# Full hand-synchronised transformer layer in one kernel: layer norm, windowed multi-query attention with rotary embedding, top-4 routed experts by block gather, and shared experts

A Trainium2 kernel in raw Bass, reviewed for correctness before it was run.

## The reference

~~~python
import numpy as np
import jax
import jax.numpy as jnp
def _softmax(x, axis=-1):
    return jax.nn.softmax(x, axis=axis)
def _gelu(x):
    return jax.nn.gelu(x, approximate=True)
def _silu(x):
    return jax.nn.silu(x)
def _sigmoid(x):
    return jax.nn.sigmoid(x)
def _layernorm(x, axis=-1, eps=1e-05):
    m = jnp.mean(x, axis=axis, keepdims=True)
    v = jnp.var(x, axis=axis, keepdims=True)
    return (x - m) / jnp.sqrt(v + eps)
def _scatter_add(tgt, idx, src, axis=0):
    return tgt.at[idx].add(src)
def _segment_sum(src, seg, n):
    return jax.ops.segment_sum(src, seg, n)
kernel_name = 'mk_prb_d1_jaxref_r8_b8db9f'
def setup_inputs(seed: int=0):
    np.random.seed(seed)
    _w = jnp.asarray
    def _L0_attn_setup():
        import jax, jax.numpy as jnp
        import numpy as np
        WIDTH = 256
        NUM_HEADS = 16
        HEAD_DIM = WIDTH // NUM_HEADS
        ROPE_DIMS = HEAD_DIM // 2
        WINDOW = 64
        ROPE_BASE = 10000.0
        NEG_INF = -1000000000.0
        def apply_rope(x, dims, offset=0, base=ROPE_BASE):
            L = x.shape[2]
            half = dims // 2
            pos = (offset + jnp.arange(L)).astype(x.dtype)
            inv_freq = jnp.exp(-jnp.log(jnp.asarray(base, x.dtype)) * (jnp.arange(0, dims, 2).astype(x.dtype) / dims))
            theta = pos[:, None] * inv_freq[None, :]
            cos = jnp.cos(theta)[None, None]
            sin = jnp.sin(theta)[None, None]
            x1 = x[..., :half]
            x2 = x[..., half:dims]
            rest = x[..., dims:]
            rx1 = x1 * cos - x2 * sin
            rx2 = x1 * sin + x2 * cos
            return jnp.concatenate([rx1, rx2, rest], axis=-1)
        key = jax.random.key(seed)
        ks = jax.random.split(key, 6)
        B, L, D, hd = (2, 256, WIDTH, HEAD_DIM)
        x = jax.random.normal(ks[0], (B, L, D), dtype=jnp.float32)
        Wq = jax.random.normal(ks[1], (D, D), dtype=jnp.float32) * 0.02
        Wk = jax.random.normal(ks[2], (D, hd), dtype=jnp.float32) * 0.02
        Wv = jax.random.normal(ks[3], (D, hd), dtype=jnp.float32) * 0.02
        Wo = jax.random.normal(ks[4], (D, D), dtype=jnp.float32) * 0.02
        bo = jax.random.normal(ks[5], (D,), dtype=jnp.float32) * 0.02
        return {'x': x, 'Wq': Wq, 'Wk': Wk, 'Wv': Wv, 'Wo': Wo, 'bo': bo}
    _L0_attn_in = _L0_attn_setup()
    def _L0_ffn_setup():
        import jax, jax.numpy as jnp
        import numpy as np
        B, T, D = (2, 128, 256)
        E, F, K = (64, 64, 4)
        S, HS = (2, 64 * 4)
        key = jax.random.key(seed)
        ks = jax.random.split(key, 9)
        s = 0.02
        f32 = jnp.float32
        return {'x': jax.random.normal(ks[0], (B, T, D), f32), 'router_w': jax.random.normal(ks[1], (D, E), f32) * s, 'router_bias': jnp.zeros((E,), f32), 'wg': jax.random.normal(ks[2], (E, D, F), f32) * s, 'wu': jax.random.normal(ks[3], (E, D, F), f32) * s, 'wd': jax.random.normal(ks[4], (E, F, D), f32) * s, 'swg': jax.random.normal(ks[5], (S, D, HS), f32) * s, 'swu': jax.random.normal(ks[6], (S, D, HS), f32) * s, 'swd': jax.random.normal(ks[7], (S, HS, D), f32) * s}
    _L0_ffn_in = _L0_ffn_setup()
    _d = {'L0_attn_x': _L0_attn_in['x'], 'L0_attn_Wq': _L0_attn_in['Wq'], 'L0_attn_Wk': _L0_attn_in['Wk'], 'L0_attn_Wv': _L0_attn_in['Wv'], 'L0_attn_Wo': _L0_attn_in['Wo'], 'L0_attn_bo': _L0_attn_in['bo'], 'L0_ffn_router_w': _L0_ffn_in['router_w'], 'L0_ffn_router_bias': _L0_ffn_in['router_bias'], 'L0_ffn_wg': _L0_ffn_in['wg'], 'L0_ffn_wu': _L0_ffn_in['wu'], 'L0_ffn_wd': _L0_ffn_in['wd'], 'L0_ffn_swg': _L0_ffn_in['swg'], 'L0_ffn_swu': _L0_ffn_in['swu'], 'L0_ffn_swd': _L0_ffn_in['swd']}
    _x0 = _d['L0_attn_x']
    _d['L0_attn_x'] = jax.random.normal(jax.random.fold_in(jax.random.key(seed), 1), (4, 512, 256), dtype=_x0.dtype)
    del _x0
    return _d
def reference(L0_attn_x, L0_attn_Wq, L0_attn_Wk, L0_attn_Wv, L0_attn_Wo, L0_attn_bo, L0_ffn_router_w, L0_ffn_router_bias, L0_ffn_wg, L0_ffn_wu, L0_ffn_wd, L0_ffn_swg, L0_ffn_swu, L0_ffn_swd):
    def _L0_attn_ref(x, Wq, Wk, Wv, Wo, bo):
        import jax, jax.numpy as jnp
        import numpy as np
        WIDTH = 256
        NUM_HEADS = 16
        HEAD_DIM = WIDTH // NUM_HEADS
        ROPE_DIMS = HEAD_DIM // 2
        WINDOW = 64
        ROPE_BASE = 10000.0
        NEG_INF = -1000000000.0
        def apply_rope(x, dims, offset=0, base=ROPE_BASE):
            L = x.shape[2]
            half = dims // 2
            pos = (offset + jnp.arange(L)).astype(x.dtype)
            inv_freq = jnp.exp(-jnp.log(jnp.asarray(base, x.dtype)) * (jnp.arange(0, dims, 2).astype(x.dtype) / dims))
            theta = pos[:, None] * inv_freq[None, :]
            cos = jnp.cos(theta)[None, None]
            sin = jnp.sin(theta)[None, None]
            x1 = x[..., :half]
            x2 = x[..., half:dims]
            rest = x[..., dims:]
            rx1 = x1 * cos - x2 * sin
            rx2 = x1 * sin + x2 * cos
            return jnp.concatenate([rx1, rx2, rest], axis=-1)
        B, L, D = x.shape
        H, hd = (NUM_HEADS, HEAD_DIM)
        scale = hd ** (-0.5)
        q = (x @ Wq).reshape(B, L, H, hd).transpose(0, 2, 1, 3)
        k = (x @ Wk).reshape(B, L, 1, hd).transpose(0, 2, 1, 3)
        v = (x @ Wv).reshape(B, L, 1, hd).transpose(0, 2, 1, 3)
        q = apply_rope(q, ROPE_DIMS)
        k = apply_rope(k, ROPE_DIMS)
        i = jnp.arange(L)[:, None]
        j = jnp.arange(L)[None, :]
        allowed = (i - j >= 0) & (i - j < WINDOW)
        mask = jnp.where(allowed, 0.0, NEG_INF).astype(x.dtype)
        scores = jnp.einsum('bhqd,bkd->bhqk', q, k[:, 0]) * scale
        scores = scores + mask[None, None]
        attn = jax.nn.softmax(scores, axis=-1)
        out = jnp.einsum('bhqk,bkd->bhqd', attn, v[:, 0])
        out = out.transpose(0, 2, 1, 3).reshape(B, L, D)
        return out @ Wo + bo
    def _L0_ffn_ref(x, router_w, router_bias, wg, wu, wd, swg, swu, swd):
        import jax, jax.numpy as jnp
        import numpy as np
        B, T, D = (2, 128, 256)
        E, F, K = (64, 64, 4)
        S, HS = (2, 64 * 4)
        b, t, d = x.shape
        flat = x.reshape(b * t, d)
        n = flat.shape[0]
        logits = flat @ router_w
        scores = jax.nn.softmax(logits, axis=-1)
        _, topk_idx = jax.lax.top_k(logits + router_bias, K)
        topk_scores = jnp.take_along_axis(scores, topk_idx, axis=-1)
        topk_scores = topk_scores / topk_scores.sum(axis=-1, keepdims=True)
        comb = jnp.zeros((n, E), dtype=flat.dtype).at[jnp.arange(n)[:, None], topk_idx].set(topk_scores)
        g = jax.nn.silu(jnp.einsum('nd,edf->nef', flat, wg))
        u = jnp.einsum('nd,edf->nef', flat, wu)
        routed = jnp.einsum('ne,nef,efd->nd', comb, g * u, wd)
        sg = jax.nn.silu(jnp.einsum('nd,sdh->nsh', flat, swg))
        su = jnp.einsum('nd,sdh->nsh', flat, swu)
        shared = jnp.einsum('nsh,shd->nd', sg * su, swd)
        return (routed + shared).reshape(b, t, d)
    x = L0_attn_x
    xn = _layernorm(x, axis=-1)
    x = x + _L0_attn_ref(xn, L0_attn_Wq, L0_attn_Wk, L0_attn_Wv, L0_attn_Wo, L0_attn_bo) + _L0_ffn_ref(xn, L0_ffn_router_w, L0_ffn_router_bias, L0_ffn_wg, L0_ffn_wu, L0_ffn_wd, L0_ffn_swg, L0_ffn_swu, L0_ffn_swd)
    return x
_drawn_inputs = setup_inputs
def setup_inputs(seed=0):
    import zlib
    import numpy as np
    out = dict(_drawn_inputs(seed))
    spreads = {'L0_ffn_router_bias': (0.0, 0.8)}
    factors = {'L0_attn_Wq': 8.0,
     'L0_attn_Wk': 8.0,
     'L0_attn_Wv': 3.671,
     'L0_attn_Wo': 3.648,
     'L0_attn_bo': 45.002,
     'L0_ffn_router_w': 8.0,
     'L0_ffn_wg': 8.0,
     'L0_ffn_wu': 8.0,
     'L0_ffn_wd': 8.0,
     'L0_ffn_swg': 8.0,
     'L0_ffn_swu': 8.0,
     'L0_ffn_swd': 8.0}
    for name, (base, spread) in spreads.items():
        noise = np.random.default_rng([zlib.crc32(name.encode()), seed]).standard_normal(out[name].shape)
        drawn = base * np.exp(spread * noise) if base else spread * noise
        out[name] = jnp.asarray(drawn.astype(out[name].dtype))
    for name, factor in factors.items():
        out[name] = (out[name] * factor).astype(out[name].dtype)
    return out
~~~

## The kernel

A first version; none has passed the check yet.

The kernel computes x + attention + mixture-of-experts for 2048 tokens in a single program with hand-placed semaphores. Tokens are sorted into at most 127 expert blocks of 128 rows by one-hot matmuls. Each block is gathered from DRAM, run through its expert's weights with a register-held offset, and stored to `y_d` in block order, from which each token's rows are gathered by position. Attention scores use a high/low float32r split with the row maximum folded in as an extra contraction row. SBUF regions and all eight PSUM banks are reused across phases to keep every expert weight resident.

~~~python
from contextlib import ExitStack
import numpy as np
import concourse.bass as bass
from concourse import mybir
B, L, D = 4, 512, 256
H, HD = 16, 16
ROT = HD // 4
WINDOW = 64
ROPE_BASE = 10000.0
MASKED = -1.0e9
E, F, TOPK = 64, 64, 4
S, HS = 2, 256
P = 128
NT = B * L // P
TPB = L // P
NC = D // P
QB = P // WINDOW
NBLK = (NT * P * TOPK - E) // P + E
NQK = (H + 1) * HD
NPROJ = NQK + HD + E
FC = S * HS // P
SPLIT = 64
MAXROW = 3 * HD
EPS = 1e-5
def layout_constants():
    import ml_dtypes
    pos = np.arange(L, dtype=np.float32)
    inv = np.exp(-np.log(np.float32(ROPE_BASE)) * (np.arange(0, 2 * ROT, 2).astype(np.float32) / np.float32(2 * ROT))).astype(np.float32)
    theta = (pos[:, None] * inv[None, :]).astype(np.float32)
    part = np.arange(P)
    rows = lambda a: np.ascontiguousarray(a.reshape(TPB, P, ROT).transpose(1, 0, 2).reshape(P, TPB * ROT))
    f32 = {
        "ident": np.eye(P),
        "cos": rows(np.cos(theta)),
        "sin": rows(np.sin(theta)),
        "experts": np.tile(np.arange(E), (P, 1)),
        "token": part[:, None] + P * np.arange(NT)[None, :],
        "row": part[:, None],
        "half": (part // F)[:, None],
    }
    q, j = part % WINDOW, np.arange(P)
    band = (j[None, :] > q[:, None]) & (j[None, :] <= q[:, None] + WINDOW)
    first = band & (j[None, :] >= WINDOW)
    top = (part < WINDOW)[:, None]
    cost = lambda ok: np.where(ok, 0.0, MASKED)
    b16 = {
        "identb": np.eye(P),
        "mask": cost(band),
        "mask_first": cost(first),
        "maskT": np.where(top, cost(band), 0.0),
        "maskT_first": np.where(top, cost(first), 0.0),
        "spread": np.tile(np.where(top, np.eye(P)[:, :WINDOW], 0.0), (1, H // 2)),
        "before": (part[:, None] < part[None, :]),
        "ones": np.ones((P, P)),
        "ramp": np.tile(np.arange(P), (P, 1)),
    }
    pack = lambda d, t: ({n: (a.shape[1]) for n, a in d.items()}, np.concatenate([np.asarray(a, np.float32) for a in d.values()], 1).astype(t))
    return pack(f32, np.float32), pack(b16, ml_dtypes.bfloat16)
def build(nc, x, Wq, Wk, Wv, Wo, bo, router_w, router_bias, wg, wu, wd, swg, swu, swd, c32, c16, w32, w16, out):
    f32, f32r, bf16, f16 = mybir.dt.float32, mybir.dt.float32r, mybir.dt.bfloat16, mybir.dt.float16
    i32, u32 = mybir.dt.int32, mybir.dt.uint32
    ALU, ACT, AX = mybir.AluOpType, mybir.ActivationFunctionType, mybir.AxisListType
    pe, dve, act, pool, sp = nc.tensor, nc.vector, nc.scalar, nc.gpsimd, nc.sync
    ctx = ExitStack()
    sems, count, at, seen = {}, {}, {}, {}
    def did(ins, step, item=None, by=1):
        if step not in sems:
            sems[step], count[step] = ctx.enter_context(nc.semaphore("s_" + step)), 0
        ins.then_inc(sems[step], by)
        count[step] += by
        at[step, item] = count[step]
        return ins
    def need(eng, step, item=None):
        v = at[step, item]
        if seen.get((eng.engine, step), 0) < v:
            seen[eng.engine, step] = v
            eng.wait_ge(sems[step], v)
    def landed(ins, step, item=None):
        return did(ins, step, item, 16)
    def sb(name, shape, dt=f32):
        return ctx.enter_context(nc.sbuf_tensor(name, shape, dt))
    bank = [ctx.enter_context(nc.psum_tensor(f"bank{i}", [P, 512], f32)) for i in range(8)]
    cf, cb = sb("cf", [P, c32.shape[1]]), sb("cb", [P, c16.shape[1]], bf16)
    wproj = sb("wproj", [P, NC, NPROJ])
    wsh = sb("wsh", [P, NC, 2, S, HS])
    wshd = sb("wshd", [P, FC, D])
    wo_sb = sb("wo_sb", [P, NC, D])
    wgu = sb("wgu", [P, E * 2 * NC * F])
    wdn = sb("wdn", [P, E // 2 * D])
    xnT = sb("xnT", [P, NC, NT * P])
    aT = sb("aT", [P, NC * NT * P])
    qS = sb("qS", [P, 2, QB, H // 2, WINDOW], f32r)
    kS = sb("kS", [P, 2, WINDOW + L], f32r)
    bias_sb = sb("bias_sb", [P, E])
    pos_f, pos_i = sb("pos_f", [P, NT, TOPK]), sb("pos_i", [P, NT, TOPK], i32)
    gate = sb("gate", [P, NT, TOPK])
    slot_token = sb("slot_token", [P, P], i32)
    wslice = sb("wslice", [1, 2, P], i32)
    halfmask = sb("halfmask", [P, P])
    small = sb("small", [P, 1152])
    arena = sb("arena", [P, 10016])
    xn_d = nc.dram_tensor("xn_d", (NT * P, D), f32, kind="Internal").ap()
    y_d = nc.dram_tensor("y_d", (NBLK * P, D), f32, kind="Internal").ap()
    def columns(t, widths):
        r, o = {}, 0
        for n, w in widths.items():
            r[n] = t[:, o:o + w]
            o += w
        return r
    k32, k16 = columns(cf, w32), columns(cb, w16)
    ident = k32["ident"]
    class Region:
        def __init__(self, t):
            self.t, self.o = t, 0
        def take(self, n, dt=f32):
            words = n if dt in (f32, f32r, i32, u32) else n // 2
            v = self.t[:, self.o:self.o + words]
            self.o += words
            assert self.o <= self.t.shape[1], (self.o, self.t.shape)
            return v if dt == f32 else v.bitcast(dt)
    sm = Region(small)
    stats = sm.take(TPB * 6).rearrange("p (t s) -> p t s", s=6)
    mv = sm.take(NT * 2).rearrange("p (t s) -> p t s", s=2)
    var, rstd, newt = sm.take(NT), sm.take(NT), sm.take(NT)
    top8 = sm.take(NT * 8).rearrange("p (t k) -> p t k", k=8)
    arg8 = sm.take(NT * 8, u32).rearrange("p (t k) -> p t k", k=8)
    pick = sm.take(TOPK * NT).rearrange("p (k t) -> p k t", k=TOPK)
    nblk, ends, starts, cmp = sm.take(E), sm.take(E), sm.take(E), sm.take(E)
    blk_expert, tmp1 = sm.take(1), sm.take(4)
    slot_blk, slot_row = sm.take(NT * TOPK), sm.take(NT * TOPK)
    esum, emax = sm.take(NT), sm.take(NT)
    brow = sm.take(2 * P)
    x_b = x.rearrange("b (t p) d -> b p t d", p=P)
    xio = Region(aT)
    x_in = [xio.take(TPB * D).rearrange("p (t d) -> p t d", d=D) for _ in range(2)]
    x_n = [xio.take(TPB * D).rearrange("p (t d) -> p t d", d=D) for _ in range(2)]
    def load_x(b):
        if b >= 2:
            need(sp, "normed", (b - 2) * TPB + TPB - 1)
        landed(sp.dma_start(x_in[b % 2], x_b[b]), f"x{b % 2}", b)
    load_x(0)
    rows = lambda w: w.rearrange("(p c) n -> p c n", c=NC)
    landed(act.dma_start(cf[:, :], c32), "c32")
    load_x(1)
    col = 0
    for i, (w, n) in enumerate(((Wq, H * HD), (Wk, HD), (Wv, HD), (router_w, E))):
        landed(act.dma_start(wproj[:, :, col:col + n], rows(w)), "wproj", i)
        col += n
    landed(act.dma_start(cb[:, :], c16), "c16")
    landed(act.dma_start(bias_sb[:, :], router_bias.partition_broadcast(P)), "bias")
    ar = Region(arena)
    qk = ar.take(NT * NQK).rearrange("p (t h d) -> p t h d", h=H + 1, d=HD)
    rt = Region(wdn)
    logit = rt.take(NT * E).rearrange("p (t e) -> p t e", e=E)
    biased = rt.take(NT * E).rearrange("p (t e) -> p t e", e=E)
    v0 = ar.take(NT * 32).rearrange("p (t d) -> p t d", d=32)
    v1 = ar.take(NT * 32).rearrange("p (t d) -> p t d", d=32)
    did(pool.memset(v0[:, :, :], 1.0), "v_fill")
    did(pool.memset(v1[:, :, :], 1.0), "v_fill")
    need(pool, "v_fill")
    did(pool.memset(v1[0:WINDOW, :, 0:HD], 0.0), "v_fill")
    def normalize(b):
        need(dve, f"x{b % 2}", b)
        ts = slice(b * TPB, (b + 1) * TPB)
        for t in range(TPB):
            if b:
                need(dve, "moments", b * TPB + t - TPB)
            did(dve.bn_stats(stats[:, t, :], x_in[b % 2][:, t, :]), "stats", b * TPB + t)
        for t in range(TPB):
            need(dve, "stats", b * TPB + t)
            did(dve.bn_aggr(mv[:, b * TPB + t, :], stats[:, t, :]), "moments", b * TPB + t)
        need(dve, "moments", b * TPB + TPB - 1)
        did(dve.tensor_scalar(var[:, ts], mv[:, ts, 1], EPS, None, ALU.add), "var", b)
        need(act, "var", b)
        did(act.activation(newt[:, ts], var[:, ts], ACT.Sqrt), "root", b)
        need(dve, "root", b)
        did(dve.reciprocal(rstd[:, ts], newt[:, ts]), "rs", (b, 0))
        need(dve, "rs", (b, 0))
        did(dve.tensor_tensor(newt[:, ts], rstd[:, ts], rstd[:, ts], ALU.mult), "rs", (b, 1))
        need(dve, "rs", (b, 1))
        did(dve.tensor_tensor(newt[:, ts], newt[:, ts], var[:, ts], ALU.mult), "rs", (b, 2))
        need(dve, "rs", (b, 2))
        did(dve.tensor_scalar(newt[:, ts], newt[:, ts], -0.5, 1.5, ALU.mult, ALU.add), "rs", (b, 3))
        need(dve, "rs", (b, 3))
        did(dve.tensor_tensor(rstd[:, ts], rstd[:, ts], newt[:, ts], ALU.mult), "rs", (b, 4))
        need(dve, "rs", (b, 4))
        if b >= 2:
            need(dve, f"xn{b % 2}", b - 2)
            need(dve, "x_T", (b - 2) * TPB + TPB - 1)
        for t in range(TPB):
            T = b * TPB + t
            did(dve.tensor_scalar(x_n[b % 2][:, t, :], x_in[b % 2][:, t, :], mv[:, T, 0:1], rstd[:, T:T + 1],
                                  ALU.subtract, ALU.mult), "normed", T)
        need(sp, "normed", b * TPB + TPB - 1)
        landed(sp.dma_start(xn_d[b * L:(b + 1) * L, :].rearrange("(t p) d -> p t d", p=P), x_n[b % 2]),
               f"xn{b % 2}", b)
        if b + 2 < B:
            load_x(b + 2)
    def transpose_x(T):
        b, t = divmod(T, TPB)
        need(pe, "c32")
        need(pe, "normed", T)
        if T >= 2:
            need(pe, "xT_out", T - 2)
        for c in range(NC):
            ins = pe.transpose(bank[T % 2][:, c * P:(c + 1) * P], x_n[b % 2][:, t, c::NC], ident)
        did(ins, "x_T", T)
        need(act, "x_T", T)
        did(act.activation(xnT[:, :, T * P:(T + 1) * P], bank[T % 2][:, 0:D].rearrange("p (c n) -> p c n", c=NC),
                           ACT.Copy), "xT_out", T)
    def project(T):
        need(pe, "wproj", 3)
        need(pe, "xT_out", T)
        if T >= 2:
            need(pe, "proj_qk", T - 2)
            need(pe, "proj_v", T - 2)
        o = bank[2 + T % 2]
        for c in range(NC):
            ins = pe.matmul(o[:, 0:NPROJ], xnT[:, c, T * P:(T + 1) * P], wproj[:, c, :],
                            start=c == 0, stop=c == NC - 1)
        did(ins, "proj", T)
        need(act, "proj", T)
        did(act.activation(qk[:, T].rearrange("p h d -> p (h d)"), o[:, 0:NQK], ACT.Copy), "proj_qk", T)
        need(dve, "proj_qk", T)
        if T == 0:
            need(dve, "v_fill")
        did(dve.tensor_copy(logit[:, T, :], o[:, NQK + HD:NPROJ]), "logit", T)
        did(dve.tensor_copy(v0[:, T, 0:HD], o[:, NQK:NQK + HD]), "proj_v", T)
    for b in range(B):
        normalize(b)
        for T in range(b * TPB, (b + 1) * TPB):
            transpose_x(T)
            if T >= 1:
                project(T - 1)
    project(NT - 1)
    wgu_v = wgu[:, :].rearrange("p (e g c f) -> p e g c f", e=E, g=2, c=NC)
    EG = 16
    for i in range(E // EG):
        for g, w in enumerate((wg, wu)):
            for c in range(1):
                src = w[i * EG:(i + 1) * EG].rearrange("e (p c) f -> p e c f", c=NC)
                landed(sp.dma_start(wgu_v[:, i * EG:(i + 1) * EG, g], src), "wgu", (i, g))
    landed(sp.dma_start(wshd[:, :, :], swd.rearrange("s (k p) d -> p (s k) d", p=P)), "wshd")
    for gg in range(4):
        for e in range(2):
            for gh in range(2):
                r = gg * 64 + e * 32 + gh * 16
                h = 2 * (4 * gh + gg) + e
                landed(sp.dma_start(wo_sb[r % P:r % P + HD, r // P, :], Wo[h * HD:(h + 1) * HD, :]), "wo", r)
    onehot = rt.take(TOPK * NT * E, bf16).rearrange("p (k t e) -> p k t e", k=TOPK, e=E)
    member = rt.take(NT * E, bf16).rearrange("p (t e) -> p t e", e=E)
    earlier = rt.take((NT + 1) * E, bf16).rearrange("p (t e) -> p t e", e=E)
    expo = rt.take(NT * E).rearrange("p (t e) -> p t e", e=E)
    NR = 8
    who = [rt.take(P, f16) for _ in range(NR)]
    where = [rt.take(P, f16) for _ in range(NR)]
    product = aT[:, :].rearrange("p (k t e) -> p k t e", k=TOPK, e=E)
    rank = [bank[4][:, :].rearrange("p (t e) -> p t e", e=E), bank[5][:, :].rearrange("p (t e) -> p t e", e=E)]
    total = bank[6][:, 0:E]
    route_n = [0]
    def chain(ins):
        route_n[0] += 1
        did(ins, "route", route_n[0])
        need(dve, "route", route_n[0])
    over_tiles = lambda v: v.unsqueeze(1).to_broadcast([P, NT, E])
    need(dve, "bias")
    need(dve, "c32")
    need(dve, "c16")
    need(dve, "logit", NT - 1)
    chain(dve.tensor_tensor(biased, logit, over_tiles(bias_sb[:, :]), ALU.add))
    for t in range(NT):
        ins = dve.max(top8[:, t, :], biased[:, t, :])
    chain(ins)
    for t in range(NT):
        ins = dve.max_index(arg8[:, t, :], top8[:, t, :], biased[:, t, :])
    chain(ins)
    chain(dve.tensor_copy(pick, arg8[:, :, 0:TOPK].rearrange("p t k -> p k t")))
    for k in range(TOPK):
        ins = dve.tensor_tensor(onehot[:, k], over_tiles(k32["experts"]),
                                pick[:, k, :].unsqueeze(2).to_broadcast([P, NT, E]), ALU.is_equal)
    chain(ins)
    chain(dve.tensor_tensor(member, onehot[:, 0], onehot[:, 1], ALU.add))
    chain(dve.tensor_tensor(member, member, onehot[:, 2], ALU.add))
    chain(dve.tensor_tensor(member, member, onehot[:, 3], ALU.add))
    chain(dve.memset(earlier[:, 0, :], 0.0))
    for t in range(NT):
        chain(dve.tensor_tensor(earlier[:, t + 1, :], earlier[:, t, :], member[:, t, :], ALU.add))
    at["earlier", None], sems["earlier"] = at["route", route_n[0]], sems["route"]
    need(pe, "c16")
    need(pe, "earlier")
    for t in range(NT):
        o = rank[t // 8][:, t % 8, :]
        pe.matmul(o, k16["before"], member[:, t, :], start=True, stop=False)
        pe.matmul(o, k16["ones"], earlier[:, t, :], start=False, stop=True)
    did(pe.matmul(total, k16["ones"], earlier[:, NT, :], start=True, stop=True), "ranked")
    MAGIC = float(1.5 * 2 ** 23)
    need(dve, "ranked")
    chain(dve.tensor_scalar(nblk, total, 1.0 / P, 0.5 - 1.0 / (2 * P), ALU.mult, ALU.add))
    chain(dve.tensor_scalar(nblk, nblk, MAGIC, None, ALU.add))
    chain(dve.tensor_scalar(nblk, nblk, MAGIC, None, ALU.subtract))
    chain(dve.memset(cmp, 1.0))
    chain(dve.tensor_tensor_scan(ends, cmp, nblk, 0.0, ALU.mult, ALU.add))
    chain(dve.tensor_tensor(starts, ends, nblk, ALU.subtract))
    chain(dve.tensor_scalar(starts, starts, float(P), None, ALU.mult))
    for i in range(2):
        ins = dve.tensor_tensor(biased[:, 8 * i:8 * i + 8, :], rank[i],
                                starts.unsqueeze(1).to_broadcast([P, 8, E]), ALU.add)
    chain(ins)
    for b in (B - 2, B - 1):
        need(dve, f"xn{b % 2}", b)
    need(dve, "x_T", NT - 1)
    for k in range(TOPK):
        ins = dve.tensor_tensor(product[:, k], onehot[:, k], biased, ALU.mult)
    chain(ins)
    chain(dve.tensor_reduce(pos_f[:, :, :].rearrange("p t k -> p k t"), product, AX.X, ALU.add))
    flat_pos = pos_f[:, :, :].rearrange("p t k -> p (t k)")
    chain(dve.tensor_scalar(slot_blk, flat_pos, 1.0 / P, -(0.5 - 1.0 / (2 * P)), ALU.mult, ALU.add))
    chain(dve.tensor_scalar(slot_blk, slot_blk, MAGIC, None, ALU.add))
    chain(dve.tensor_scalar(slot_blk, slot_blk, MAGIC, None, ALU.subtract))
    chain(dve.scalar_tensor_tensor(slot_row, slot_blk, -float(P), flat_pos, ALU.mult, ALU.add))
    table = bank[7][:, 0:P]
    for i in range(NT * TOPK):
        if i >= NR:
            need(dve, "tabled", i - NR)
        dve.tensor_scalar(where[i % NR], k16["ramp"], slot_row[:, i:i + 1], None, ALU.is_equal)
        did(dve.tensor_scalar(who[i % NR], k16["ramp"], slot_blk[:, i:i + 1],
                              k32["token"][:, i // TOPK:i // TOPK + 1], ALU.is_equal, ALU.mult), "onehots", i)
        need(pe, "onehots", i)
        did(pe.matmul(table, where[i % NR], who[i % NR], start=i == 0, stop=i == NT * TOPK - 1), "tabled", i)
    did(dve.tensor_scalar(cmp, ends, k32["row"], None, ALU.is_le), "blk_cmp")
    need(dve, "blk_cmp")
    chain(dve.tensor_reduce(blk_expert, cmp, AX.X, ALU.add))
    chain(dve.tensor_scalar(blk_expert, blk_expert, float(E - 1), None, ALU.min))
    at["blk_expert", None], sems["blk_expert"] = at["route", route_n[0]], sems["route"]
    need(dve, "tabled", NT * TOPK - 1)
    chain(dve.tensor_copy(slot_token[:, :], table))
    did(dve.tensor_copy(pos_i[:, :, :], pos_f[:, :, :]), "slots")
    diag = brow[:, 0:P]
    chain(dve.tensor_scalar(diag, ident, blk_expert, None, ALU.mult))
    onesf = brow[:, P:2 * P]
    chain(dve.memset(onesf, 1.0))
    at["diag", None], sems["diag"] = at["route", route_n[0]], sems["route"]
    need(pe, "diag")
    expert_row = bank[6][:, P:2 * P]
    did(pe.matmul(expert_row, onesf, diag, start=True, stop=True), "expert_row")
    need(dve, "expert_row")
    chain(dve.tensor_scalar(diag, expert_row, float(E // 2), None, ALU.is_ge))
    chain(dve.tensor_scalar(halfmask[:, :], diag, k32["half"], None, ALU.is_equal))
    chain(dve.scalar_tensor_tensor(onesf, diag, -float(E // 2), expert_row, ALU.mult, ALU.add))
    chain(dve.tensor_scalar(wslice[0:1, 0, :], expert_row[0:1, :], 2.0 * NC * F, None, ALU.mult))
    did(dve.tensor_scalar(wslice[0:1, 1, :], onesf[0:1, :], float(D), None, ALU.mult), "wslice")
    chain(dve.tensor_reduce(emax, logit, AX.X, ALU.max))
    did(dve.tensor_tensor(expo, logit, emax.unsqueeze(2).to_broadcast([P, NT, E]), ALU.subtract), "shifted")
    need(act, "shifted")
    did(act.activation(expo, expo, ACT.Exp), "expo")
    need(dve, "expo")
    chain(dve.tensor_reduce(esum, expo, AX.X, ALU.add))
    chain(dve.reciprocal(esum, esum))
    for k in range(TOPK):
        ins = dve.tensor_tensor(product[:, k], onehot[:, k], expo, ALU.mult)
    chain(ins)
    chain(dve.tensor_reduce(gate[:, :, :].rearrange("p t k -> p k t"), product, AX.X, ALU.add))
    over_k = lambda v: v.unsqueeze(2).to_broadcast([P, NT, TOPK])
    chain(dve.tensor_tensor(gate[:, :, :], gate[:, :, :], over_k(esum), ALU.mult))
    chain(dve.tensor_reduce(emax, gate[:, :, :], AX.X, ALU.add))
    chain(dve.reciprocal(emax, emax))
    did(dve.tensor_tensor(gate[:, :, :], gate[:, :, :], over_k(emax), ALU.mult), "gate")
    wdn_v = wdn[:, :].rearrange("p (j d) -> p j d", d=D)
    need(sp, "gate")
    for h in range(2):
        landed(sp.dma_start(wdn_v[h * F:(h + 1) * F], wd[h * E // 2:(h + 1) * E // 2].rearrange("j f d -> f j d")),
               "wdn", h)
    qtok = [ar.take(H * SPLIT).rearrange("p (h c) -> p h c", c=SPLIT) for _ in range(2)]
    ktok = [ar.take(2 * SPLIT).rearrange("p (e c) -> p e c", c=SPLIT) for _ in range(2)]
    later = Region(wsh[:, :, :, :, :].rearrange("p c g s h -> p (c g s h)"))
    probs = [later.take(H * WINDOW) for _ in range(2)]
    oT = ar.take(4 * P).rearrange("p (g n) -> p g n", g=4)
    a_tok = ar.take(D)
    rope = [ar.take((H + 1) * ROT).rearrange("p (h d) -> p h d", d=ROT) for _ in range(4)]
    negmax = [ar.take(H) for _ in range(2)]
    negmaxT = [ar.take(P) for _ in range(2)]
    rden = ar.take(H)
    k_scaled = ar.take(HD)
    for i in range(2):
        did(pool.memset(qtok[i][:, :, :], 0.0), "fill", ("q", i))
        did(pool.memset(ktok[i][:, :, :], 0.0), "fill", ("k", i))
        did(pool.memset(kS[:, i, 0:WINDOW].bitcast(u32), 0), "fill", ("kS", i))
    need(pool, "fill", ("kS", 1))
    for i in range(2):
        did(pool.memset(ktok[i][:, :, MAXROW:MAXROW + 1], 1.0), "fill", ("one", i))
    pool_n = [0]
    def pchain(ins):
        pool_n[0] += 1
        did(ins, "prep", pool_n[0])
        need(pool, "prep", pool_n[0])
    def rotate(T):
        t = T % TPB
        need(pool, "c32")
        need(pool, "proj_qk", T)
        x1, x2 = qk[:, T, :, 0:ROT], qk[:, T, :, ROT:2 * ROT]
        cs = k32["cos"][:, t * ROT:(t + 1) * ROT].unsqueeze(1).to_broadcast([P, H + 1, ROT])
        sn = k32["sin"][:, t * ROT:(t + 1) * ROT].unsqueeze(1).to_broadcast([P, H + 1, ROT])
        pool.tensor_tensor(rope[0], x1, cs, ALU.mult)
        pool.tensor_tensor(rope[1], x2, sn, ALU.mult)
        pool.tensor_tensor(rope[2], x1, sn, ALU.mult)
        pchain(pool.tensor_tensor(rope[3], x2, cs, ALU.mult))
        pool.tensor_tensor(x1, rope[0], rope[1], ALU.subtract)
        pchain(pool.tensor_tensor(x2, rope[2], rope[3], ALU.add))
        q, k = qk[:, T, 0:H, :], qk[:, T, H, :]
        qt, kt = qtok[T % 2], ktok[T % 2]
        if T >= 2:
            need(pool, "qk_T", T - 2)
        pchain(pool.tensor_scalar(k_scaled, k, HD ** -0.5, None, ALU.mult))
        pool.tensor_copy(qt[:, :, 0:HD].bitcast(f32r), q)
        pchain(pool.tensor_copy(kt[:, :, 0:HD].bitcast(f32r), k_scaled.unsqueeze(1).to_broadcast([P, 2, HD])))
        pool.tensor_copy(qt[:, :, HD:2 * HD], qt[:, :, 0:HD])
        pool.tensor_copy(kt[:, :, 2 * HD:3 * HD], kt[:, :, 0:HD])
        pool.tensor_tensor(qt[:, :, 2 * HD:3 * HD], q, qt[:, :, 0:HD], ALU.subtract)
        did(pool.tensor_tensor(kt[:, :, HD:2 * HD], k_scaled.unsqueeze(1).to_broadcast([P, 2, HD]),
                               kt[:, :, 0:HD], ALU.subtract), "rotated", T)
    def shift_v(b):
        ts = slice(b * TPB, (b + 1) * TPB)
        need(sp, "proj_v", b * TPB + TPB - 1)
        need(sp, "v_fill")
        landed(sp.dma_start(v1[WINDOW:P, ts, 0:HD], v0[0:WINDOW, ts, 0:HD]), f"v1_{b}")
        landed(sp.dma_start(v1[0:WINDOW, b * TPB + 1:(b + 1) * TPB, 0:HD],
                            v0[WINDOW:P, b * TPB:(b + 1) * TPB - 1, 0:HD]), f"v1_{b}")
    last7 = [None]
    def bank7(eng_need=True):
        if last7[0]:
            need(pe, *last7[0])
    def stack(T):
        b, t = divmod(T, TPB)
        need(pe, "rotated", T)
        for i in range(2):
            o = bank[4 + i]
            if T >= 1:
                need(pe, "q_out", (T - 1, i))
            elif i == 0:
                need(pe, "slots")
            for g in range(4):
                ins = pe.transpose(o[:, g * P:(g + 1) * P],
                                   qtok[T % 2][:, 2 * (4 * i + g):2 * (4 * i + g) + 2, :].rearrange("p h c -> p (h c)"), ident)
            did(ins, "q_T", (T, i))
        bank7()
        did(pe.transpose(bank[7][:, 0:P], ktok[T % 2].rearrange("p e c -> p (e c)"), ident), "qk_T", T)
        for i in range(2):
            need(act, "q_T", (T, i))
            if T >= 2:
                need(act, "by_key", (T - 2, QB - 1))
            did(act.activation(qS[:, T % 2, :, 4 * i:4 * i + 4, :],
                               bank[4 + i][:, :].rearrange("p (g s q) -> p s g q", g=4, s=QB), ACT.Copy), "q_out", (T, i))
        need(dve, "qk_T", T)
        if t == 0 and b >= 2:
            need(dve, "by_key", ((b - 1) * TPB - 1, QB - 1))
        did(dve.tensor_copy(kS[:, b % 2, WINDOW + t * P:WINDOW + (t + 1) * P], bank[7][:, 0:P]), "k_out", T)
        last7[0] = ("k_out", T)
    def maxima(T, s):
        b, t = divmod(T, TPB)
        w = t * P + s * WINDOW
        need(pe, "k_out", T)
        need(pe, "q_out", (T, 1))
        need(pe, "c16")
        if (T, s) != (0, 0):
            need(pe, "max", (T, s - 1) if s else (T - 1, QB - 1))
        m = k16["mask_first" if t == 0 and s == 0 else "mask"].unsqueeze(1).to_broadcast([P, 4, P])
        for e in range(2):
            pe.matmul(bank[e][:, :].rearrange("p (g n) -> p g n", g=4), k16["identb"], m, start=True, stop=False, skip_group_check=True)
        for e in range(2):
            r = slice(SPLIT * e, SPLIT * e + MAXROW)
            for g in range(4):
                ins = pe.matmul(bank[e][:, g * P:(g + 1) * P],
                                qS[r, T % 2, s, 2 * g:2 * g + 2, :].rearrange("p g q -> p (g q)"),
                                kS[r, b % 2, w:w + P], start=False, stop=True, skip_group_check=True)
            did(ins, "by_query", (T, s, e))
        if s == 0 and T >= 2:
            need(dve, "max_T", T - 2)
        for e in range(2):
            need(dve, "by_query", (T, s, e))
            did(dve.tensor_reduce(negmax[T % 2][:, s * 8 + 4 * e:s * 8 + 4 * e + 4],
                                  bank[e][:, :].rearrange("p (g n) -> p g n", g=4), AX.X, ALU.max, negate=True),
                "max", (T, s) if e else (T, s, 0))
    def place_maxima(T):
        need(pe, "max", (T, QB - 1))
        bank7()
        did(pe.transpose(bank[7][0:H, 0:P], negmax[T % 2], ident), "max_T", T)
        need(dve, "max_T", T)
        if T >= 2:
            need(dve, f"placed{T % 2}", T - 2)
        did(dve.tensor_copy(negmaxT[T % 2][0:H, :], bank[7][0:H, 0:P]), "max_out", T)
        last7[0] = ("max_out", T)
        need(sp, "max_out", T)
        need(sp, "q_out", (T, 1))
        for s in range(QB):
            for e in range(2):
                src = negmaxT[T % 2][s * 8 + 4 * e:s * 8 + 4 * e + 4, :]
                dst = qS[SPLIT * e + MAXROW:SPLIT * e + MAXROW + 1, T % 2, s, :, :].bitcast(f32)
                landed(sp.dma_start(dst, src.rearrange("g (i q) -> g i q", i=2)), f"placed{T % 2}", T)
    def scores(T, s):
        b, t = divmod(T, TPB)
        n, w = QB * T + s, t * P + s * WINDOW
        need(pe, f"placed{T % 2}", T)
        if n >= 1:
            need(pe, "exp", n - 1)
        m = k16["maskT_first" if t == 0 and s == 0 else "maskT"]
        for e in range(2):
            pe.matmul(bank[2 + e][:, :], m, k16["spread"], start=True, stop=False)
        for e in range(2):
            r = slice(SPLIT * e, SPLIT * e + MAXROW + 1)
            ins = pe.matmul(bank[2 + e][:, :].rearrange("p (g q) -> p g q", g=8), kS[r, b % 2, w:w + P],
                            qS[r, T % 2, s, :, :], start=False, stop=True)
            did(ins, "by_key", (T, s) if e else (T, s, 0))
        if n >= 2:
            need(act, "weighted", n - 2)
        for e in range(2):
            need(act, "by_key", (T, s) if e else (T, s, 0))
            did(act.activation(probs[n % 2][:, e * 512:(e + 1) * 512], bank[2 + e][:, :], ACT.Exp), "exp",
                n if e else (n, 0))
    def weigh(T, s):
        n = QB * T + s
        need(pe, "exp", n)
        if s == 1:
            v = v0[:, T, :]
        else:
            v = v1[:, T, :]
            need(pe, f"v1_{T // TPB}")
        if s == 0 and T:
            need(pe, "o_out", T - 1)
        for j in range(4):
            ins = pe.matmul(bank[6][32 * j:32 * j + 32, s * 256:(s + 1) * 256], v,
                            probs[n % 2][:, j * 256:(j + 1) * 256], start=True, stop=True)
        did(ins, "weighted", n)
    def finish_attention(T):
        need(act, "weighted", QB * T + 1)
        if T:
            need(act, "o_T", T - 1)
        did(act.activation(oT.rearrange("p g (s q) -> p s g q", s=QB),
                           bank[6][:, :].rearrange("p (s g q) -> p s g q", s=QB, g=4), ACT.Copy), "o_out", T)
        need(pe, "o_out", T)
        bank7()
        for g in range(4):
            ins = pe.transpose(bank[7][:, g * P:(g + 1) * P], oT[:, g, :], ident)
        did(ins, "o_T", T)
        need(dve, "o_T", T)
        o = bank[7][:, :].rearrange("p (j c) -> p j c", c=2 * HD)
        if T:
            need(dve, "a_T", T - 1)
        did(dve.reciprocal(rden.unsqueeze(2), o[:, :, HD:HD + 1]), "rden", T)
        need(dve, "rden", T)
        did(dve.tensor_tensor(a_tok.rearrange("p (j c) -> p j c", c=HD), o[:, :, 0:HD],
                              rden.unsqueeze(2).to_broadcast([P, H, HD]), ALU.mult), "a_tok", T)
        last7[0] = ("a_tok", T)
        need(pe, "a_tok", T)
        for c in range(NC):
            ins = pe.transpose(bank[7][:, c * P:(c + 1) * P], a_tok[:, c * P:(c + 1) * P], ident)
        did(ins, "a_T", T)
        need(act, "a_T", T)
        if T == 0:
            need(act, "gate")
        did(act.activation(aT[:, :].rearrange("p (c n) -> p c n", c=NC)[:, :, T * P:(T + 1) * P],
                           bank[7][:, 0:D].rearrange("p (c n) -> p c n", c=NC), ACT.Copy), "aT", T)
        last7[0] = ("aT", T)
    for b in range(B):
        shift_v(b)
    need(pe, "expert_row")
    last7[0] = ("slots", None)
    rotate(0)
    rotate(1)
    for T in range(NT + 1):
        if T < NT:
            stack(T)
            if T + 2 < NT:
                rotate(T + 2)
            maxima(T, 0)
        if T:
            scores(T - 1, 0)
        if T < NT:
            maxima(T, 1)
        if T:
            weigh(T - 1, 0)
            scores(T - 1, 1)
        if T < NT:
            place_maxima(T)
        if T:
            weigh(T - 1, 1)
            finish_attention(T - 1)
    need(sp, "weighted", QB * NT - 1)
    for g, w in enumerate((swg, swu)):
        for s in range(S):
            landed(sp.dma_start(wsh[:, :, g, s, :], rows(w[s])), "wsh", (g, s))
    rg = Region(arena)
    NX = 6
    xg = [rg.take(D) for _ in range(NX)]
    xgT = [rg.take(D) for _ in range(2)]
    sg = [rg.take(F) for _ in range(2)]
    hh = [rg.take(2 * F).rearrange("p (i f) -> p i f", i=2) for _ in range(2)]
    hT = [rg.take(P) for _ in range(2)]
    NY = 3
    yb = [rg.take(D) for _ in range(NY)]
    def gather(i):
        if i == 0:
            need(pool, "a_tok", NT - 1)
            need(pool, "route", route_n[0])
            for b in (B - 2, B - 1):
                need(pool, f"xn{b % 2}", b)
        if i >= NX:
            need(pool, "g_T", i - NX)
        landed(pool.indirect_dma_start(out=xg[i % NX], out_offset=None, in_=xn_d,
                                       in_offset=bass.IndirectOffsetOnAxis(ap=slot_token[:, i:i + 1], axis=0)),
               f"gather{i % NX}", i)
    def turn(i):
        need(pe, f"gather{i % NX}", i)
        if i >= 2:
            need(pe, "gT_out", i - 2)
        elif i == 0:
            need(pe, "aT", NT - 1)
            need(pe, "max", (NT - 1, QB - 1))
        for c in range(NC):
            ins = pe.transpose(bank[i % 2][:, c * P:(c + 1) * P], xg[i % NX][:, c::NC], ident)
        did(ins, "g_T", i)
        need(dve, "g_T", i)
        if i >= 2:
            need(dve, "up", i - 2)
        did(dve.tensor_copy(xgT[i % 2], bank[i % 2][:, 0:D]), "gT_out", i)
    def up(i):
        if i == 0:
            need(pe, "wslice")
            need(pe, "exp", QB * NT - 1)
            need(pe, "wgu", (E // EG - 1, 1))
        need(pe, "gT_out", i)
        if i >= 2:
            need(pe, "h", i - 2)
        with pe.register(f"up{i}") as r:
            pe.reg_load(r, wslice[0:1, 0, i:i + 1])
            o = pe.snap(r, min_val=0, max_val=(E - 1) * 2 * NC * F)
            w = wgu[:, bass.ds(o, 2 * NC * F)].rearrange("p (g c f) -> p g c f", g=2, c=NC)
            for c in range(NC):
                ins = pe.matmul(bank[2 + i % 2][:, 0:2 * F].rearrange("p (g f) -> p g f", g=2),
                                xgT[i % 2][:, c * P:(c + 1) * P], w[:, :, c, :], start=c == 0, stop=c == NC - 1)
        did(ins, "up", i)
        need(act, "up", i)
        if i >= 2:
            need(act, "h", i - 2)
        did(act.activation(sg[i % 2], bank[2 + i % 2][:, 0:F], ACT.Silu), "silu", i)
        need(dve, "silu", i)
        if i >= 2:
            need(dve, "h_T", i - 2)
        did(dve.tensor_tensor(hh[i % 2], bank[2 + i % 2][:, F:2 * F].unsqueeze(1).to_broadcast([P, 2, F]),
                              sg[i % 2].unsqueeze(1).to_broadcast([P, 2, F]), ALU.mult), "h", i)
    def turn_h(i):
        need(pe, "h", i)
        if i >= 2:
            need(pe, "hT_out", i - 2)
        did(pe.transpose(bank[4 + i % 2][:, 0:P], hh[i % 2].rearrange("p i f -> p (i f)"), ident), "h_T", i)
        need(act, "h_T", i)
        if i >= 2:
            need(act, "down", i - 2)
        did(act.activation(hT[i % 2], bank[4 + i % 2][:, 0:P], ACT.Copy, scale=halfmask[:, i:i + 1]), "hT_out", i)
    def down(i):
        if i == 0:
            need(pe, "wdn", 1)
        need(pe, "hT_out", i)
        if i >= 2:
            need(pe, "y_out", i - 2)
        with pe.register(f"down{i}") as r:
            pe.reg_load(r, wslice[0:1, 1, i:i + 1])
            o = pe.snap(r, min_val=0, max_val=(E // 2 - 1) * D)
            ins = pe.matmul(bank[6 + i % 2][:, 0:D], hT[i % 2], wdn[:, bass.ds(o, D)], start=True, stop=True)
        did(ins, "down", i)
        eng = act if i % 2 else dve
        need(eng, "down", i)
        if i >= NY:
            need(eng, f"y{i % NY}", i - NY)
        if i % 2:
            did(act.activation(yb[i % NY], bank[6 + i % 2][:, 0:D], ACT.Copy), "y_out1", i)
        else:
            did(dve.tensor_copy(yb[i % NY], bank[6 + i % 2][:, 0:D]), "y_out0", i)
        at["y_out", i] = at[f"y_out{i % 2}", i]
        need(sp, f"y_out{i % 2}", i)
        landed(sp.dma_start(y_d[i * P:(i + 1) * P, :], yb[i % NY]), f"y{i % NY}", i)
    base_need = need
    def need(eng, step, item=None):
        if step == "y_out":
            step = f"y_out{item % 2}"
        base_need(eng, step, item)
    for i in range(NBLK):
        gather(i)
        if i >= 0:
            turn(i)
        if i >= 1:
            up(i - 1)
        if i >= 2:
            turn_h(i - 2)
        if i >= 3:
            down(i - 3)
    up(NBLK - 1)
    turn_h(NBLK - 2)
    down(NBLK - 3)
    turn_h(NBLK - 1)
    down(NBLK - 2)
    down(NBLK - 1)
    sgl = [rg.take(512) for _ in range(2)]
    hs = rg.take(FC * L).rearrange("p (k n) -> p k n", k=FC)
    yk = [rg.take(TOPK * D).rearrange("p (k d) -> p k d", k=TOPK) for _ in range(2)]
    xr = [rg.take(D) for _ in range(2)]
    acc = [rg.take(D) for _ in range(2)]
    bo_sb = rg.take(D)
    x_t = x.rearrange("b (t p) d -> (b t) p d", p=P)
    out_t = out.rearrange("b (t p) d -> (b t) p d", p=P)
    need(act, "a_tok", NT - 1)
    landed(act.dma_start(bo_sb, bo.partition_broadcast(P)), "bo")
    def shared_up(b):
        for k in range(FC):
            n = b * FC + k
            s, f0 = divmod(k * P, HS)
            for g in range(2):
                o = bank[2 * g + n % 2]
                if n >= 2:
                    need(pe, "hs", n - 2)
                elif n == 0:
                    need(pe, "wsh", (1, 1))
                    need(pe, "h", NBLK - 1)
                    need(pe, "gT_out", NBLK - 1)
                for c in range(NC):
                    ins = pe.matmul(o[:, :], wsh[:, c, g, s, f0:f0 + P], xnT[:, c, b * L:(b + 1) * L],
                                    start=c == 0, stop=c == NC - 1)
            did(ins, "shared", n)
            need(act, "shared", n)
            if n >= 2:
                need(act, "hs", n - 2)
            did(act.activation(sgl[n % 2], bank[n % 2][:, :], ACT.Silu), "sgl", n)
            need(dve, "sgl", n)
            if b and k == 0:
                need(dve, "projected", b * TPB - 1)
            did(dve.tensor_tensor(hs[:, k, :], sgl[n % 2], bank[2 + n % 2][:, :], ALU.mult), "hs", n)
    def fetch(T):
        if T == 0:
            for i in range(NY):
                need(pool, f"y{(NBLK - 1 - i) % NY}", NBLK - 1 - i)
            need(pool, "slots")
        if T >= 2:
            need(pool, "summed", T - 2)
        for k in range(TOPK):
            landed(pool.indirect_dma_start(out=yk[T % 2][:, k, :], out_offset=None, in_=y_d,
                                           in_offset=bass.IndirectOffsetOnAxis(ap=pos_i[:, T, k:k + 1], axis=0)),
                   f"yk{T % 2}", (T, k))
        if T >= 2:
            need(sp, "summed", T - 2)
        elif T == 0:
            need(sp, "a_tok", NT - 1)
        landed(sp.dma_start(xr[T % 2], x_t[T]), f"xr{T % 2}", T)
    def project_out(T):
        t = T % TPB
        o = bank[4 + T % 2]
        if T == 0:
            for r in (240,):
                need(pe, "wo", r)
            need(pe, "wshd")
        if T >= 2:
            need(pe, "summed0", T - 2)
        elif T == 0:
            need(pe, "hT_out", NBLK - 1)
        need(pe, "hs", (T // TPB) * FC + FC - 1)
        aTv = aT[:, :].rearrange("p (c n) -> p c n", c=NC)
        for c in range(NC):
            pe.matmul(o[:, 0:D], aTv[:, c, T * P:(T + 1) * P], wo_sb[:, c, :], start=c == 0, stop=False)
        for k in range(FC):
            ins = pe.matmul(o[:, 0:D], hs[:, k, t * P:(t + 1) * P], wshd[:, k, :], start=False, stop=k == FC - 1)
        did(ins, "projected", T)
    def total_up(T):
        a = acc[T % 2]
        need(dve, "projected", T)
        if T == 0:
            need(dve, "bo")
            need(dve, "gate")
        if T >= 2:
            need(dve, f"out{T % 2}", T - 2)
        did(dve.tensor_tensor(a, bank[4 + T % 2][:, 0:D], bo_sb, ALU.add), "summed0", T)
        need(dve, "summed0", T)
        need(dve, f"xr{T % 2}", T)
        did(dve.tensor_tensor(a, a, xr[T % 2], ALU.add), "sum", (T, -1))
        need(dve, "sum", (T, -1))
        for k in range(TOPK):
            need(dve, f"yk{T % 2}", (T, TOPK - 1))
            did(dve.scalar_tensor_tensor(a, yk[T % 2][:, k, :], gate[:, T, k:k + 1], a, ALU.mult, ALU.add),
                "sum" if k < TOPK - 1 else "summed", (T, k) if k < TOPK - 1 else T)
            if k < TOPK - 1:
                need(dve, "sum", (T, k))
        need(sp, "summed", T)
        landed(sp.dma_start(out_t[T], a), f"out{T % 2}", T)
    shared_up(0)
    fetch(0)
    fetch(1)
    for T in range(NT):
        project_out(T)
        if T % TPB == TPB - 1 and T + 1 < NT:
            shared_up(T // TPB + 1)
        total_up(T)
        if T + 2 < NT:
            fetch(T + 2)
    for T in (NT - 2, NT - 1):
        need(sp, f"out{T % 2}", T)
    ctx.close()
_INS = ["x", "Wq", "Wk", "Wv", "Wo", "bo", "router_w", "router_bias", "wg", "wu", "wd", "swg", "swu", "swd"]
def kernel(**inputs):
    import concourse.bacc as bacc
    from concourse.bass_utils import run_bass_kernel_spmd
    nc = bacc.Bacc("TRN2", target_bir_lowering=False, num_devices=1)
    (w32, c32), (w16, c16) = layout_constants()
    arrays = {f"in_{n}": np.ascontiguousarray(inputs[("L0_attn_" if n in ("x", "Wq", "Wk", "Wv", "Wo", "bo") else "L0_ffn_") + n])
              for n in _INS}
    arrays["const32"], arrays["const16"] = c32, c16
    args = [nc.dram_tensor(n, a.shape, mybir.dt.from_np(a.dtype), kind="ExternalInput").ap() for n, a in arrays.items()]
    out = nc.dram_tensor("out_0", (B, L, D), mybir.dt.float32, kind="ExternalOutput").ap()
    build(nc, *args, w32, w16, out)
    r = run_bass_kernel_spmd(nc, [arrays], core_ids=[0])
    return r.results[0]["out_0"]
~~~

## The check

The check is the build for the chip, then a run in the instruction-level simulator with its race detector on. The run must end, and the outputs must be finite and agree with the reference within bounds. The ways it can end:

A. it passes
B. a data race: two accesses to the same memory (SBUF, PSUM or DRAM) that nothing orders, a PSUM bank conflict among them
C. a semaphore race: a wait that different increments can meet, or an increment or clear that is not ordered with a wait and can change what the wait sees
D. deadlock or hang: instructions wait on each other for ever, whether the build finds the cycle, the simulator stops, or the run times out
E. NaN or inf turns up in an output or on the way
F. wrong values: finite, but they differ from the reference by more than the check allows
G. a read of memory that was never written or still holds another tile's data, or an access out of bounds
H. the build refuses the kernel: no space, an operand or instruction that the hardware rules do not allow, or a check of the builder such as low-precision accumulation
I. the chip stops the program with an error

## The review, before the run

**Capacity.** The listed SBUF tensors sum to 212,808 bytes per partition. The Trainium skill's SBUF page gives about 208 KiB usable (212,992), so they fit with under 200 bytes spare. Region use stays inside its backing: `ar` 9040 and `rg` 9856 of 10016 words, `sm` 1101 of 1152, `rt` 7200 of 8192. `probs` fills `wsh` exactly. About 96 semaphores are created.

**Semaphores.** Each step raised through `did` or `landed` has its own semaphore, raised by one engine or one DMA stream. Steps raised by several DMAs in flight (`wproj` 64, `wgu` 128, `wo` 256, `placed`, `yk`) are waited on only at the full count. `y_out` is split into `y_out0` and `y_out1` because DVE and ACT alternate. The redefined `need` maps it correctly, since i and i-2 share parity.

**PSUM banks.**
- Banks 0/1: `maxima` waits for the previous `max`. `turn(0)` waits for `max` of the last tile.
- Banks 2/3: `scores` waits for `exp` n-1. At n=0, PE has already waited for `k_out` and `q_out`, which follow every projection read on DVE and ACT.
- Banks 4/5: the first `stack` waits for `slots`, after the `rank` reads.
- Bank 6: the first `weigh` has no direct wait on the `expert_row` readers. However, `k_out` of tile 0 follows them on DVE, and PE waited for it.
- Bank 7: `last7` carries the last reader through k, maxima, o and a. `turn(0)` waits for the last `aT` before `down(1)`.

**Buffer reuse.**
- `x_n` under `product`: waits for the last `xn` stores and `x_T`.
- Routing scratch under `wdn`: SP waits for `gate`.
- `probs` under `wsh`: SP waits for the last `weighted`.
- `xg`, `xgT`, `sg`, `hh`, `hT`, `yb`, `yk`, `xr`, `acc`: each writer waits for the reader one rotation back.
- `qS`: ACT waits for `by_key` of T-2. The DMA into rows 48 and 112 waits for `q_out`, and the maxima matmuls read only rows 0–47 and 64–111.
- `kS`: batch 2 waits for `by_key` of tile 3.

**Same-engine dependencies.** DVE routing uses `chain`, Pool uses `pchain`, and the Newton and sum steps wait on themselves. No unprotected read-after-write was found.

**Deadlock.** SP holds `shift_v` behind `gate`, but `gate` needs nothing from attention. PE, ACT and DVE orders in the attention and expert loops depend only on work already issued.

**Indices.** A count of 128 gives 1.496 and rounds to one block; 129 gives 1.504 and rounds to two. The total is at most 127 blocks, all written to `y_d`. Token ids up to 2047 are exact in f16. Weight offsets end at 63·256+256 = 16384 and 31·256+256 = 8192. Output column `g*64 + e*32 + gh*16` belongs to head `2*(4*gh+g)+e`, matching the `wo_sb` loads. v1 covers tokens from 64 before the tile, matching `w = t*P`.

**Uninitialised reads.** `qtok` and `ktok` are zeroed, the `kS` pad is zero, and `v1`'s leading half is zero with ones in the denominator columns. Unused slots gather token 0.

**Numerics.** The mask reaches PSUM before the scores, so allowed entries start from zero. Rounding of the maximum row shifts a whole softmax row and cancels. Router logits stay fp32.

**PSUM accumulation.** The PSUM page says a start clears bits over the bank, not data. The four sub-block matmuls in `maxima` rely on one full-bank start, which is valid. The `rank` groups run one after another.

**Least trusted place.** The `placed` DMA writes an unrounded f32 row into a float32r operand through `.bitcast(f32)`, from a [4,2,64] source to a [1,8,64] destination. Element order agrees (g, i, q), and the DMA page forces the f32 view on a hardware queue. A builder rule on float32r producers or on equal shapes would stop it here. The partition-96 output in `weigh` is the next such place, though the tensor-engine page lists 96 as legal.

A 0.52, B 0.11, C 0.03, D 0.04, E 0.02, F 0.07, G 0.03, H 0.17, I 0.01

Forecast: A

## The result

The version passed the check.

## Why

The only evidence is one pass. The reasons below come from the code, and every slip named is "not run".

**Attention pipeline order.** PE issues `maxima(T, 0)` before `scores(T - 1, 0)`, so a buffer refilled in `stack(T)` cannot wait for tile T-1's scores. Two double buffers keep to this.
- `qS` is indexed by `T % 2`, and ACT waits for `need(act, "by_key", (T - 2, QB - 1))`. Those scores are issued in loop trip T-1, before `stack(T)`.
- `kS` is indexed by `b % 2`. At tile 8, b is 2, and `need(dve, "by_key", ((b - 1) * TPB - 1, QB - 1))` names tile 3, whose scores PE issues in trip 4.
- With a single `kS` and the same one wait per batch, that wait would name tile 7, although tile 8 writes columns 64 to 191, which tile 5 is the last of batch 1 to read. PE would stand in `maxima(8, 0)` on `k_out` of tile 8, with `scores(7, 0)` later in its program, and DVE would wait for those scores. As an order that is a deadlock, though here `need` would already stop with a KeyError while the kernel is traced, because `by_key` of tile 7 is not yet in `at`.

**Banks reused without a direct wait.**
- `expert_row` in bank 6 is read by DVE up to the first `wslice` write (the second reads `onesf`). The first `weigh` has no wait naming them. PE waited for `k_out` of tile 0 in `maxima`, and DVE issues that copy after those reads.
- The first `maxima` has no `max` to wait for. Its banks 0 and 1 were last read by ACT's `xT_out` copies, and `project` has PE wait on `need(pe, "xT_out", T)` through the last tile.
- Bank 7 passes from reader to reader through `last7`. Omitting the update `last7[0] = ("max_out", T)` would let `finish_attention` overwrite the transposed maxima during the copy.

**Accumulation groups.** Each `maxima` bank has one full-width mask matmul with `start=True`, followed by four column blocks with `start=False`. A `start=True` on a later block would clear the bank's written bits. The blocks still to come would then overwrite the mask instead of adding to it.

**Storage under other names.**
- `product` covers the whole of `aT`, where `x_n` lived. DVE first waits for the last `xn` stores and for `x_T`, and ACT's first write to `aT` waits on `need(act, "gate")`.
- The routing scratch lies in `wdn`, and SP waits for `gate` before loading the weights.
- `probs` fills `wsh`, and SP waits for `weighted` of the last half-tile.

**Semaphores of alternating engines.** Output blocks are copied by ACT or DVE according to parity. `y_out0` and `y_out1` keep the two counts apart, and the second `need` chooses between them from the item. One shared count could be met by the other engine's increment.

**Slot arithmetic.** Adding `0.5 - 1.0 / (2 * P)` before the `MAGIC` rounding gives 1.496 for 128 tokens, hence one block, and 1.504 for 129, hence two. An offset of 0.5 would put a full block on a rounding tie. `earlier` is bf16 but no entry exceeds 16, so it is exact. Token ids end at 2047, which f16 holds exactly.

**Selection and weights.** Top-4 uses `biased`. The gates use `logit`, which is never overwritten before the exponent. `biased` is later reused for positions, so taking the gates from it would be wrong.

**The maximum row.** The build accepted the `placed` copy from `[4, 2, 64]` into row 48 or 112 through `.bitcast(f32)`, and the run agreed with the reference.

The pass does not settle the numeric margin, how near any router decision came to flipping, or whether other inputs would pass.

## On a chip

The Trainium skill's page on ScalarE gives up to 165 ULP measured error for exp and a loose budget for sqrt, though the code follows the root with a Newton step. Nothing shown tells how the chip's PE treats the unrounded maximum row read as float32r, or how close the router's choices come to a tie there.

## The review in hindsight

The forecast was right. The deciding step was following indirect orders instead of stopping at a missing wait, above all for bank 6: "`k_out` of tile 0 follows them on DVE, and PE waited for it". The chosen least trusted place, the `placed` DMA, was a fair one, and the pass settles it for the builder and the simulator.

Two steps were thinner than the rest. For the attention loop's use of banks 0 and 1 the review says only "`maxima` waits for the previous `max`", which leaves the first trip open. The `xT_out` wait in `project` closes it.

The deadlock paragraph says the loops "depend only on work already issued" without counting. PE issues `maxima(T, 0)` ahead of `scores(T - 1, 0)`, so the claim rests on the `T - 2` in the `qS` wait and on the batch parity of `kS`. The review quoted both waits under buffer reuse but did not use them for the cycle question.

## What to carry to other kernels

When a software pipeline issues the next tile's work before the current tile's last reads, compare each refill wait with the order in which the reader's engine issues its work; the wait must cover the last reads of the bytes refilled, and those reads must come, in that order, before the reader's own wait for the refill. Where a bank is reused with no wait naming its last reader, look for a later signal from the same engine, raised by an engine instruction or a drain, that the writer has already waited for, and treat the first trip separately. In a PSUM bank with several accumulation groups open at once in the same quadrants, keep one start, on the first matmul there (here the mask matmul over the whole bank), and give the later blocks `start=False`, because the Trainium skill's PSUM page says a start clears the written bits of the whole bank in the quadrants it writes.
